# A change to a kernel

A Trainium2 kernel in Tile. Each change is traced through the code before it is run; then its result is given, and at the end why.

## The inputs

From the reference program:

~~~python
kernel_name = 'mk_decoder_preln_d1_seqx_r4_f050b2'
~~~

The reference program's inputs, by name, type and shape:

~~~text
x: float32 [2, 512, 1024]
ctx_4096: float32 [2, 1024, 1024]
L0_attn_w_in: float32 [2568, 1024]
L0_attn_conv_w: float32 [1536, 4]
L0_attn_conv_b: float32 [1536]
L0_attn_A_log: float32 [8]
L0_attn_D: float32 [8]
L0_attn_dt_bias: float32 [8]
L0_attn_w_out: float32 [1024, 1024]
L0_attn_ln1_w: float32 [1024]
L0_attn_ln2_w: float32 [1024]
L0_attn_gate_w: float32 [3584, 1024]
L0_attn_up_w: float32 [3584, 1024]
L0_attn_down_w: float32 [1024, 3584]
L0_xattn_x1_scale: float32 [1]
L0_xattn_x1_zp: float32 [1]
L0_xattn_x2_scale: float32 [1]
L0_xattn_x2_zp: float32 [1]
L0_ffn_w1: float32 [3584, 1024]
L0_ffn_mean_w1: float32 [3584, 1024]
L0_ffn_w2: float32 [1024, 3584]
L0_ffn_mean_w2: float32 [1024, 3584]
L0_ffn_w3: float32 [3584, 1024]
L0_ffn_mean_w3: float32 [3584, 1024]
~~~

## The kernel

This version passes the check below. Parts that the changes do not touch are left out, as marked.

~~~python
from contextlib import ExitStack
import numpy as np
import concourse.bass as bass
import concourse.bacc as bacc
import concourse.tile as tile
from concourse import mybir
from concourse.bass_utils import run_bass_kernel_spmd
from concourse.masks import make_identity
F32 = mybir.dt.float32
BF16 = mybir.dt.bfloat16
AF = mybir.ActivationFunctionType
ALU = mybir.AluOpType
AX = mybir.AxisListType
PSUM = bass.MemoryType.PSUM
P = 128
NB = 2
L = 512
D = 1024
KC = D // P
NT = NB * L // P
TPB = L // P
INTER = 3584
GW = 256
NG = INTER // GW
GS = GW // P
HEADS = 8
GROUPS = 2
HPG = HEADS // GROUPS
QMAX = 255.0
EPS = 1e-5
MID = 128.0
ROUND = 12582912.0
def decoder(ctx, tc, a, out):
# ... lines 34 to 40 stand in the diff
    for t in range(NT):
        if t % 2 == 0:
            pairs.append(xpool.tile([P, 2, D], F32, tag=f"x{t}", name=f"x{t}"))
        xt = pairs[-1][:, t % 2, :]
        nc.sync.dma_start(xt, a["x"][t * P : (t + 1) * P, :])
        xr.append(xt)
    ident = const.tile([P, P], F32, name="ident")
    make_identity(nc, ident)
    ones = const.tile([P, P], F32, name="ones")
    nc.gpsimd.memset(ones, 1.0)
    causal = const.tile([P, P], F32, name="causal")
    nc.gpsimd.memset(causal, 0.0)
    nc.gpsimd.affine_select(
# ... lines 54 to 60 stand in the diff
        nc.sync.dma_start(tl, src)
        return tl
    ln1 = load("ln1", [P, KC], a["ln1_w"])
    ln2 = load("ln2", [P, KC], a["ln2_w"])
    wdt = load("wdt", [P, KC, HEADS], a["w_dt"])
    convw = load("convw", [P, 12, 4], a["conv_w"])
    convb = load("convb", [P, 12], a["conv_b"])
    alog = load("alog", [P, HEADS], a["A_log"].partition_broadcast(P))
    dskip = load("dskip", [P, HEADS], a["D"].partition_broadcast(P))
    dtb = load("dtb", [P, HEADS], a["dt_bias"].partition_broadcast(P))
    quant = {n: load(n, [P, 1], a[n].partition_broadcast(P)) for n in ("x1_scale", "x1_zp", "x2_scale", "x2_zp")}
    def rsqrt_eps(name, v, scale=None):
        e = small.tile([P, 1], F32, tag="rs_e", name=f"{name}_e")
        if scale is None:
            nc.vector.tensor_scalar(e, v, EPS, None, ALU.add)
# ... lines 76 to 89 stand in the diff
        nc.scalar.activation(junk, src, AF.Square, accum_out=ss)
        return rsqrt_eps(name, ss, 1.0 / D)
    def to_feature_major(name, pool, src, dst, t, w=None, tag="tr"):
        c = (t % TPB) * P
        for half in range(2):
            ps = pool.tile([P, 4, P], F32, tag=tag, name=f"{name}_{t}_{half}")
            for i in range(4):
                k = half * 4 + i
                nc.tensor.transpose(ps[:, i, :], src[:, k * P : (k + 1) * P], ident)
# ... lines 99 to 107 stand in the diff
    for n in ("x1", "x2"):
        inv[n] = const.tile([P, 1], F32, name=f"inv_{n}")
        nc.vector.reciprocal(inv[n], quant[f"{n}_scale"])
        off[n] = const.tile([P, 1], F32, name=f"off_{n}")
        nc.vector.tensor_scalar(off[n], quant[f"{n}_zp"], -1.0, MID, ALU.mult, ALU.add)
    s12 = const.tile([P, 1], F32, name="s12")
    nc.vector.tensor_tensor(s12, quant["x1_scale"], quant["x2_scale"], ALU.mult)
    s12e = {}
    for n in ("x1", "x2"):
        s12e[n] = const.tile([P, 1], F32, name=f"s12e_{n}")
        nc.vector.tensor_tensor(s12e[n], s12, off[n], ALU.mult)
    de2 = const.tile([P, 1], F32, name="de2")
    nc.vector.tensor_scalar(de2, off["x2"], float(D), None, ALU.mult)
    ones16 = const.tile([P, P], BF16, name="ones16")
    nc.vector.memset(ones16, 1.0)
    def codes(out16, v):
        nc.vector.tensor_scalar(v, v, 0.0, ROUND, ALU.max, ALU.add)
        nc.vector.tensor_scalar(out16, v, ROUND + QMAX, ROUND + MID, ALU.min, ALU.subtract)
    def ctx_codes(b, i):
        v = cx.tile([P, 2 * D], F32, tag="v", name=f"ctx{b}{i}")
        src = a["ctx"][b, i * 2 * P : (i + 1) * 2 * P, :].rearrange("(k p) n -> p k n", p=P)
        nc.sync.dma_start(v.rearrange("p (k n) -> p k n", k=2), src)
        nc.scalar.activation(v, v, AF.Identity, bias=quant["x2_zp"], scale=inv["x2"])
# ... lines 131 to 326 stand in the diff
        wt = wp.tile(list(shape), F32, tag=tag, name=name)
        nc.sync.dma_start(wt, src)
        return wt
    def tiles_waited(**kw):
        return tc.tile_pool(reuse_waits="tile", **kw)
    A_SLOT = {1: 0, 2: 1, 4: 2, 5: 3, 6: 4, 7: 5, 3: 6}
    B_SLOT = {1: 0, 2: 1, 3: 2, 5: 3, 6: 4, 7: 5, 4: 6}
    def add(out_, x, y):
# ... lines 335 to 344 stand in the diff
            sub(b12[:, :, cs], b12[:, :, cs], b11[:, :, cs])
            sub(t2[:, :, cs], b22[:, :, cs], b12[:, :, cs])
            sub(t4[:, :, cs], b21[:, :, cs], t2[:, :, cs])
        return {1: b11, 2: b21, 3: b22, 4: t4, 5: b12, 6: t2, 7: t3}
    def weight_blocks(pool, name, w):
        a11, a12 = w[:, :4, :P], w[:, 4:, :P]
        a21, a22 = w[:, :4, P:], w[:, 4:, P:]
        s = pool.tile([P, 3, 4, P], F32, tag="s", name=f"{name}s")
        s2, s3, s4 = (s[:, i, :, :] for i in range(3))
        sub(s3, a11, a21)
        add(a21, a21, a22)
        sub(s2, a21, a11)
        sub(s4, a12, s2)
        return {1: a11, 2: a12, 3: s4, 4: a22, 5: a21, 6: s2, 7: s3}
    psum = ctx.enter_context(tiles_waited(name="bank", bufs=1, space=PSUM))
# ... lines 360 to 371 stand in the diff
                    start=not onto and k == 0, stop=k == 3, skip_group_check=onto,
                )
        def t(self, x):
            return self.pl["p1" if x == "p1" else "tmp"].tile([P, L], F32, tag="tmp", name=f"{self.name}{x}")
        def begin(self):
            self.mm("a", 1)
            self.p1 = self.t("p1")
            nc.scalar.copy(self.p1, self.banks["a"])
        def c11(self):
            self.mm("a", 2, True)
        def others(self, then=lambda: None):
            ps = self.banks
            u2, u3, c22 = (self.t(x) for x in ("u2", "u3", "c22"))
            self.mm("b", 6)
            add(u2, self.p1, ps["b"])
            self.mm("c", 5)
            self.mm("d", 4)
            self.mm("b", 7, True)
            add(u3, self.p1, ps["b"])
            add(c22, u3, ps["c"])
            then()
            add(u3, u3, ps["d"])
            self.mm("c", 3, True)
            add(u2, u2, ps["c"])
            return ps["a"], u2, u3, c22
        def whole(self):
            self.begin()
            return self.others(self.c11)
    def down_blocks(t8):
        b12, b11, b21, b22, t1, t2, t3, t4 = (t8[:, i, :] for i in range(8))
        sub(t3, b22, b12)
        sub(t1, b12, b11)
        sub(t2, b22, t1)
        sub(t4, b21, t2)
    def hidden_blocks(h):
        a11, a12, a22, a21, s2, s3, s4 = (h[:, i, :] for i in range(7))
        sub(s3, a11, a21)
# ... lines 409 to 414 stand in the diff
        return pl
    def first_products(name, act, pl, gw, uw):
# ... lines 417 to 423 stand in the diff
            p.c11()
        return both
    def gates(name, act, acts, g, pl, weights, side, begun):
        dram = [
# ... lines 428 to 434 stand in the diff
                    gate, up = begun
# ... lines 436 to 442 stand in the diff
                nc.sync.dma_start(dram[1][i], t8[:, 1:, :])
                gc = gate.others() if i == 0 else gate.whole()
                sg = [gate.t("s")] + list(gc[1:])
                for o, c in zip(sg, gc):
                    nc.scalar.activation(o, c, AF.Silu)
                side(i, pl["raw"])
                uc = up.others() if i == 0 else up.whole()
                h = pl["hp"].tile([P, 7, L], F32, tag="h", name=f"{name}h{i}")
                for slot, s_, u_ in zip((0, 3, 1, 2), sg, uc):
                    nc.vector.tensor_tensor(h[:, slot, :], s_, u_, ALU.mult)
# ... lines 453 to 462 left out
    H, Q = NG // 2, 256
    def down(name, dram, space, places, finish, work):
        with ExitStack() as g:
            ex = g.enter_context(tiles_waited(name=f"{name}ex", bufs=1))
            tmp = g.enter_context(tiles_waited(name=f"{name}ot", bufs=4))
            if space:
                g.enter_context(tiles_waited(name=f"{name}sk", bufs=1)).tile([P, space], F32, name=f"{name}sk")
            op = [g.enter_context(tiles_waited(name=f"{name}op{j}", bufs=1)) for j in range(12)]
            keep = ex.tile([P, 4, 2, Q], F32, tag="keep", name=f"{name}keep")
            for n, p in enumerate((1, 6, 2, 5, 3, 7, 4)):
                raw = {}
                for j, x in enumerate(("a11", "b11", "b22", "a22", "a21", "b12", "a12", "b21")):
                    dr, slot = (dram[0], A_SLOT[p]) if x[0] == "a" else (dram[1], B_SLOT[p])
# ... lines 476 to 479 left out
                for x in order:
                    tl, dr, slot, col = raw[x]
                    for c in range(H):
                        nc.sync.dma_start(tl[:, c, :], dr[c][:, slot, col * Q : col * Q + Q])
                a11, b11, b22, a22, a21, b12, a12, b21 = (v[0] for v in raw.values())
# ... lines 485 to 496 left out
                def t(x):
                    return tmp.tile([P, 2, Q], F32, tag="t", name=f"{name}{p}{x}")
                def use(th, dh, v):
                    def into(i, j, v):
                        d = pairs[2 * i + th][:, :, 512 * j + Q * dh : 512 * j + Q * dh + Q]
                        add(d, d, v)
                    u = keep[:, 2 * th + dh, :, :]
                    if p == 1:
                        nc.scalar.copy(u, v)
                        into(0, 0, v)
                    elif p in (6, 7):
                        add(u, u, v)
                        for ij in ((0, 1),) if p == 6 else ((1, 0), (1, 1)):
                            into(*ij, u)
                    else:
                        for ij in {2: ((0, 0),), 5: ((0, 1), (1, 1)), 3: ((0, 1),), 4: ((1, 0),)}[p]:
                            into(*ij, v)
# ... lines 514 to 549 left out
                work()
                if n:
                    mm("e", 7)
                add(v, v, ps["e"])
                use(1, 1, v)
                add(u2, u2, ps["e"])
                work()
                mm("d", 4)
                add(u2, u2, ps["d"])
                use(1, 0, u2)
                done(1)
                work()
    sums = const.tile([P, 3, NG], F32, name="sums")
# ... lines 563 to 568 stand in the diff
        t8 = pl["t8"].tile([P, 8, 512], F32, tag="t8", name=f"down{i}")
        nc.sync.dma_start(t8[:, :4, :], a["down_w"][i])
        return gw, uw, t8
    def ffn_pair(wp, n, i, why):
        return [
            flat(load_w(wp, tag, a[x][i], f"{why}{x}{i}", (P, 4, 512) if n == "w2" else (P, KC, GW)))
            for tag, x in (("raw", n), ("base", f"mean_{n}"))
        ]
    def abs_sums(i, wp):
        for j, (n, _) in enumerate(FFN):
# ... lines 579 to 584 stand in the diff
    acts = ExitStack()
    x3T = [acts.enter_context(tc.tile_pool(name="x3a", bufs=1, side="right", reuse_waits="tile")).tile([P, KC, L], F32, name="x3T0")]
    turn = [0]
    class psx:
        @staticmethod
        def tile(shape, _, tag, name):
            turn[0] += 1
            return bank((3, 5, 7)[turn[0] % 3], name, shape)
    q = ExitStack()
    xp = q.enter_context(tc.tile_pool(name="xp", bufs=1, side="right", reuse_waits="tile"))
    tot = const.tile([P, 3], F32, name="tot")
    coeff = const.tile([P, 3], F32, name="coeff")
    def find_coeff():
        nc.vector.tensor_reduce(tot, sums, AX.X, ALU.add)
        ps = psx.tile([P, 512], F32, tag="x", name="cps2")
        nc.tensor.matmul(ps[:, 0:3], ones, tot, start=True, stop=True)
        nc.vector.tensor_scalar(coeff, ps[:, 0:3], 1.0 / (INTER * D), None, ALU.mult)
    def normalized(name, out_, src, mul=None, plus=None):
        mv, rstd = layernorm_stats(name, src)
        b = small.tile([P, 1], F32, tag="nb", name=f"{name}b")
        if mul is not None:
            sc = small.tile([P, 1], F32, tag="nsc", name=f"{name}sc")
            nc.vector.tensor_tensor(sc, rstd, mul, ALU.mult)
            rstd = sc
# ... lines 609 to 611 left out
        nc.scalar.activation(out_, src, AF.Identity, bias=b, scale=rstd)
    class Context:
        def __init__(self, b):
            self.b = b
# ... lines 616 to 622 left out
        def column(self, half):
            hs = slice(half * 512, half * 512 + 512)
            ps = psx.tile([P, 512], F32, tag="x", name=f"cs{self.b}{half}")
# ... lines 626 to 629 left out
            n = xp.tile([P, D], F32, tag="ra", bufs=2, name=f"q{t}")
            normalized(f"q{t}", n, xr[t], inv["x1"], quant["x1_zp"])
            codes(n, n)
            junk = xp.tile([P, D], BF16, tag="rb", name=f"qj{t}")
            rs = small.tile([P, 1], F32, tag="ss", name=f"q_rs{t}")
            nc.scalar.activation(junk, n, AF.Copy, accum_out=rs)
            nc.vector.tensor_tensor(rs, rs, s12e["x2"], ALU.mult)
# ... lines 637 to 649 left out
            n = xp.tile([P, D], F32, tag="ra", bufs=2, name=f"f{t}")
# ... lines 651 to 673 left out
        for _ in range(2):
# ... lines 675 to 677 left out
    x3T.append(acts.enter_context(tiles_waited(name="x3b", bufs=1)).tile([P, KC, L], F32, name="x3T1"))
    g = ExitStack()
    pl = open_pools(g, "f", ("p1", "sp", "w", "ap", "hp", "raw"))
# ... lines 681 to 698 left out
    first = first_products("f", x3T, pl, *begun)
# ... lines 700 to 709 left out
def kernel(**inputs):
# ... lines 711 to 713 left out
    def out_groups(w):
        blocks = w.T.reshape(NG, GS, P, 2, 512).transpose(0, 2, 1, 3, 4).reshape(NG, P, 4, 512)
        return blocks[:, :, [1, 0, 2, 3], :]
    w_in = f["w_in"]
# ... lines 718 to 725 left out
    laid = {
        "x": f["x"].reshape(NB * L, D),
        "ctx": f["ctx_4096"],
        "w_in": np.concatenate(order).reshape(GROUPS, 5, GW, KC, P).transpose(0, 1, 4, 3, 2),
        "w_dt": w_in[2560:].reshape(HEADS, KC, P).transpose(2, 1, 0),
        "conv_w": f["conv_w"].reshape(12, P, 4).transpose(1, 0, 2),
        "conv_b": f["conv_b"].reshape(12, P).T,
        "ln1_w": f["ln1_w"].reshape(KC, P).T,
        "ln2_w": f["ln2_w"].reshape(KC, P).T,
        "w_out": f["w_out"].T,
        "down_w": out_groups(f["down_w"]),
        "w2": out_groups(f["w2"]),
        "mean_w2": out_groups(f["mean_w2"]),
    }
    for n in ("gate_w", "up_w", "w1", "mean_w1", "w3", "mean_w3"):
# ... lines 741 to 747 stand in the diff
        arrays[f"in_{n}"] = v
        args[n] = nc.dram_tensor(f"in_{n}", v.shape, mybir.dt.from_np(v.dtype), kind="ExternalInput").ap()
    out = nc.dram_tensor("out_x", (NB * L, D), F32, kind="ExternalOutput").ap()
    with tile.TileContext(nc) as tc:
        with ExitStack() as ctx:
            decoder(ctx, tc, args, out)
    r = run_bass_kernel_spmd(nc, [arrays], core_ids=[0])
    return r.results[0]["out_x"].reshape(NB, L, D)
~~~

## The check

Each version is built for the chip and then run in the instruction-level simulator with its race detector on. The run must end, and the outputs must be finite and agree with the reference within bounds. A version can fail by a data race, a semaphore race, a deadlock, NaN or inf, wrong values, a read of memory that it has not written, or a refusal by the build. The simulator fills memory that was never written with NaN and refuses most reads of bytes that still belong to an earlier tile. Tile gives a tile its slot at its first write; tiles of one tag take their slots in the order in which the code first writes them, while other ready work may be reordered; a deadlock over slots is found when the kernel is built.

## Change 1, to the kernel above

~~~diff
--- before.py
+++ after.py
@@ -34,7 +34,7 @@
     nc = tc.nc
     const = ctx.enter_context(tc.tile_pool(name="const", bufs=1))
     xpool = ctx.enter_context(tc.tile_pool(name="xres", bufs=1))
-    small = ctx.enter_context(tc.tile_pool(name="small", bufs=4))
+    small = ctx.enter_context(tc.tile_pool(name="small", bufs=3))
     acts = ExitStack()
     actp = acts.enter_context(tc.tile_pool(name="actT", bufs=2))
     xr, pairs = [], []
@@ -54,7 +54,7 @@
         out=causal, in_=causal, compare_op=ALU.is_ge, fill=-1e30, base=0,
         pattern=[[1, P]], channel_multiplier=-1,
     )
-    mhalf = const.tile([P, 1], F32, name="mhalf")
+    mhalf = const.tile([P, 2], F32, name="mhalf")
     nc.gpsimd.memset(mhalf, -0.5)
     def load(name, shape, src):
         tl = const.tile(shape, F32, name=name)
@@ -76,14 +76,17 @@
         else:
             nc.vector.tensor_scalar(e, v, scale, EPS, ALU.mult, ALU.add)
         r = small.tile([P, 1], F32, tag="rs_r", name=f"{name}_r")
-        nc.gpsimd.tensor_tensor(r, e, mhalf, ALU.pow)
+        nc.gpsimd.tensor_tensor(r, e, mhalf[:, 0:1], ALU.pow)
         return r
-    def layernorm_stats(name, src):
+    def moments(name, src):
         st = small.tile([P, 2, 6], F32, tag="bn_s", name=f"{name}_st")
         for i in range(2):
             nc.vector.bn_stats(st[:, i, :], src[:, i * 512 : (i + 1) * 512])
         mv = small.tile([P, 2], F32, tag="bn_a", name=f"{name}_mv")
         nc.vector.bn_aggr(mv, st.rearrange("p a b -> p (a b)"))
+        return mv
+    def layernorm_stats(name, src):
+        mv = moments(name, src)
         return mv, rsqrt_eps(name, mv[:, 1:2])
     def rms_scale(name, src, junk):
         ss = small.tile([P, 1], F32, tag="ss", name=f"{name}_ss")
@@ -99,9 +102,12 @@
             d = dst[:, half * 4 : half * 4 + 4, c : c + P]
             if w is None:
                 nc.scalar.copy(d, ps)
+            elif half == 0:
+                wb = w[:, :4].unsqueeze(2).to_broadcast([P, 4, P])
+                nc.vector.tensor_tensor(d, ps, wb, ALU.mult)
             else:
-                wb = w[:, half * 4 : half * 4 + 4].unsqueeze(2).to_broadcast([P, 4, P])
-                nc.vector.tensor_tensor(d, ps, wb, ALU.mult)
+                for i in range(4):
+                    nc.scalar.activation(d[:, i, :], ps[:, i, :], AF.Identity, scale=w[:, 4 + i : 5 + i])
     def act_tiles(name):
         return [actp.tile([P, KC, L], F32, tag="act", name=f"{name}{b}") for b in range(NB)]
     inv, off = {}, {}
@@ -131,196 +137,6 @@
         c16 = cx.tile([P, 2 * D], BF16, tag="c", name=f"cc{b}{i}")
         codes(c16, v)
         nc.sync.dma_start(c2d[b][:, 2 * i : 2 * i + 2, :], c16.rearrange("p (k n) -> p k n", k=2))
-    c2d = [tc.dram_tile([P, KC, D], BF16, name=f"c2d{b}") for b in range(NB)]
-    stats = const.tile([P, NT, 2], F32, name="stats")
-    with ExitStack() as m:
-        wa = m.enter_context(tc.tile_pool(name="wa", bufs=4))
-        rows = m.enter_context(tc.tile_pool(name="rows", bufs=2))
-        zp = m.enter_context(tc.tile_pool(name="z", bufs=4))
-        scan = ExitStack()
-        cp = scan.enter_context(tc.tile_pool(name="C", bufs=2))
-        xb = scan.enter_context(tc.tile_pool(name="xb", bufs=2))
-        wk = scan.enter_context(tc.tile_pool(name="work", bufs=2))
-        dtp = scan.enter_context(tc.tile_pool(name="dt", bufs=1))
-        ps2 = m.enter_context(tc.tile_pool(name="ps2", bufs=2, space=PSUM))
-        ps1 = m.enter_context(tc.tile_pool(name="ps1", bufs=1, space=PSUM))
-        h1T = act_tiles("h1T")
-        for t in range(NT):
-            mv, rstd = layernorm_stats(f"ln1_{t}", xr[t])
-            nc.vector.tensor_copy(stats[:, t, 0:1], mv[:, 0:1])
-            nc.vector.tensor_copy(stats[:, t, 1:2], rstd)
-            hid = rows.tile([P, D], F32, tag="ra", name=f"hid{t}")
-            nc.vector.tensor_scalar(hid, xr[t], stats[:, t, 0:1], stats[:, t, 1:2], ALU.subtract, ALU.mult)
-            h1 = rows.tile([P, D], F32, tag="rb", bufs=1, name=f"h1_{t}")
-            rr = rms_scale(f"rms1_{t}", hid, h1)
-            nc.vector.tensor_scalar(h1, hid, rr, None, ALU.mult)
-            to_feature_major("h1T", ps2, h1, h1T[t // TPB], t, ln1)
-        dps = ps1.tile([P, NT, HEADS], F32, tag="cb", name="dps")
-        for t in range(NT):
-            c = (t % TPB) * P
-            for k in range(KC):
-                nc.tensor.matmul(
-                    dps[:, t, :], h1T[t // TPB][:, k, c : c + P], wdt[:, k, :],
-                    start=(k == 0), stop=(k == KC - 1),
-                )
-        NC = NT * HEADS
-        def dtile(name):
-            return dtp.tile([P, NT, HEADS], F32, name=name)
-        dv, de, du, dr, dt, da, cs = (dtile(n) for n in ("dv", "de", "du", "dr", "dt", "da", "cs"))
-        nc.vector.tensor_tensor(dv, dps, dtb.unsqueeze(1).to_broadcast([P, NT, HEADS]), ALU.add)
-        nc.vector.scalar_tensor_tensor(de, dv, -1.0, dv, ALU.mult, ALU.min)
-        nc.scalar.activation(de, de, AF.Exp)
-        nc.vector.tensor_scalar(du, de, 1.0, None, ALU.add)
-        nc.scalar.activation(dt, du, AF.Ln)
-        nc.vector.reciprocal(dr, du)
-        nc.vector.tensor_scalar(du, du, -1.0, None, ALU.add)
-        nc.vector.tensor_tensor(de, de, du, ALU.subtract)
-        nc.vector.tensor_tensor(de, de, dr, ALU.mult)
-        nc.vector.tensor_tensor(dt, dt, de, ALU.add)
-        nc.vector.tensor_scalar(dv, dv, 0.0, None, ALU.max)
-        nc.vector.tensor_tensor(dt, dt, dv, ALU.add)
-        aneg = const.tile([P, HEADS], F32, name="aneg")
-        nc.scalar.activation(aneg, alog, AF.Exp)
-        nc.vector.tensor_scalar(aneg, aneg, -1.0, None, ALU.mult)
-        nc.vector.tensor_tensor(da, dt, aneg.unsqueeze(1).to_broadcast([P, NT, HEADS]), ALU.mult)
-        aps = ps2.tile([P, 4, P], F32, tag="tr", name="aps")
-        nc.tensor.transpose(aps[:NC, 0, :], da.rearrange("p t h -> p (t h)"), ident)
-        csr = dtp.tile([NC, P], F32, name="csr")
-        nc.vector.tensor_tensor_scan(csr, ones[:NC, :], aps[:NC, 0, :], 0.0, ALU.mult, ALU.add)
-        cps = ps2.tile([P, 4, P], F32, tag="tr", name="cps")
-        nc.tensor.transpose(cps[:, 0, :NC], csr, ident[:NC, :NC])
-        nc.vector.tensor_copy(cs.rearrange("p t h -> p (t h)"), cps[:, 0, :NC])
-        def project(g):
-            w = []
-            for i in range(5):
-                wt = wa.tile([P, KC, GW], F32, tag="w", name=f"win{g}_{i}")
-                nc.sync.dma_start(wt, a["w_in"][g, i])
-                w.append(wt)
-            got = [dict(), dict()]
-            for b in range(NB):
-                got[b]["x"] = xb.tile([P, L], F32, tag="x", name=f"mx{g}{b}")
-                got[b]["B"] = xb.tile([P, L], F32, tag="B", name=f"mB{g}{b}")
-                got[b]["C"] = cp.tile([P, HPG, L], F32, tag="C", name=f"mC{g}{b}")
-                got[b]["z"] = zp.tile([P, HPG, L], F32, tag="z", name=f"mz{g}{b}")
-            for j in range(10):
-                wt = w[j // 2][:, :, (j % 2) * P : (j % 2 + 1) * P]
-                for b in range(NB):
-                    ps = ps2.tile([P, L], F32, tag="proj", name=f"pj{g}_{j}_{b}")
-                    for k in range(KC):
-                        nc.tensor.matmul(ps, wt[:, k, :], h1T[b][:, k, :], start=(k == 0), stop=(k == KC - 1))
-                    o = got[b]
-                    if j >= 6:
-                        nc.scalar.activation(o["z"][:, j - 6, :], ps, AF.Silu)
-                        continue
-                    ch = g if j == 0 else 2 + g if j == 1 else 4 + HPG * g + j - 2
-                    dst = o["x"] if j == 0 else o["B"] if j == 1 else o["C"][:, j - 2, :]
-                    acc = wk.tile([P, L], F32, tag="tmp", bufs=4, name=f"acc{g}_{j}_{b}")
-                    nc.vector.tensor_scalar(acc, ps, convw[:, ch, 3:4], convb[:, ch : ch + 1], ALU.mult, ALU.add)
-                    for s in range(1, 4):
-                        nc.vector.scalar_tensor_tensor(
-                            acc[:, s:], ps[:, : L - s], convw[:, ch, 3 - s : 4 - s], acc[:, s:], ALU.mult, ALU.add
-                        )
-                    nc.scalar.activation(dst, acc, AF.Silu)
-                    if j < 2:
-                        key = "xt" if j == 0 else "Bt"
-                        o[key] = xb.tile([P, TPB, P], F32, tag=key, name=f"m{key}{g}{b}")
-                        tp = ps2.tile([P, 4, P], F32, tag="tr", name=f"tp{g}_{j}_{b}")
-                        for c in range(TPB):
-                            nc.tensor.transpose(tp[:, c, :], dst[:, c * P : (c + 1) * P], ident)
-                        nc.scalar.copy(o[key], tp)
-            return got
-        def scan_chunk(g, b, c, o, state):
-            t = b * TPB + c
-            h0 = HPG * g
-            cols = slice(c * P, (c + 1) * P)
-            nm = f"{g}{b}{c}"
-            rep = wk.tile([P, HPG, P], F32, tag="tmp", bufs=4, name=f"rep{nm}")
-            nc.gpsimd.tensor_copy(rep, cs[:, t, h0 : h0 + HPG].unsqueeze(2).to_broadcast([P, HPG, P]))
-            csb = ps2.tile([P, HPG, P], F32, tag="tr", name=f"csb{nm}")
-            for h in range(HPG):
-                nc.tensor.transpose(csb[:, h, :], rep[:, h, :], ident)
-            dec = wk.tile([P, HPG, P], F32, tag="dec", name=f"dec{nm}")
-            for h in range(HPG):
-                nc.vector.scalar_tensor_tensor(
-                    dec[:, h, :], csb[:, h, :], cs[:, t, h0 + h : h0 + h + 1], causal, ALU.subtract, ALU.min
-                )
-            nc.scalar.activation(dec, dec, AF.Exp)
-            nc.gpsimd.tensor_tensor(
-                dec, dec, dt[:, t, h0 : h0 + HPG].unsqueeze(2).to_broadcast([P, HPG, P]), ALU.mult
-            )
-            cb = ps1.tile([P, HPG, P], F32, tag="cb", name=f"cb{nm}")
-            nc.tensor.matmul(cb, o["B"][:, cols], o["C"][:, :, cols], start=True, stop=True)
-            att = wk.tile([P, HPG, P], F32, tag="att", name=f"att{nm}")
-            nc.vector.tensor_tensor(att, dec, cb, ALU.mult)
-            y = ps2.tile([P, HPG, P], F32, tag="y", name=f"y{nm}")
-            nc.tensor.matmul(y, o["xt"][:, c, :], att, start=True, stop=(c == 0))
-            if c > 0:
-                grow = wk.tile([P, HPG, P], F32, tag="grow", name=f"grow{nm}")
-                nc.scalar.activation(grow, csb, AF.Exp)
-                chunk = small.tile([P, HPG], F32, tag="chunk", name=f"chunk{nm}")
-                nc.vector.tensor_copy(chunk, grow[:, :, P - 1])
-                nc.gpsimd.tensor_tensor(grow, o["C"][:, :, cols], grow, ALU.mult)
-                for h in range(HPG):
-                    nc.tensor.matmul(y[:, h, :], state[:, h, :], grow[:, h, :], start=False, stop=(h == HPG - 1))
-            if c < TPB - 1:
-                xs = wk.tile([P, HPG, P], F32, tag="tmp", bufs=4, name=f"xs{nm}")
-                nc.gpsimd.tensor_tensor(
-                    xs, o["xt"][:, c, :].unsqueeze(1).to_broadcast([P, HPG, P]),
-                    dec[:, :, P - 1 : P].to_broadcast([P, HPG, P]), ALU.mult,
-                )
-                st = ps1.tile([P, HPG, P], F32, tag="st", name=f"st{nm}")
-                nc.tensor.matmul(st, o["Bt"][:, c, :], xs, start=True, stop=True)
-                new = wk.tile([P, HPG, P], F32, tag=f"state{b}", name=f"state{nm}")
-                if c == 0:
-                    nc.vector.tensor_copy(new, st)
-                else:
-                    for h in range(HPG):
-                        nc.vector.scalar_tensor_tensor(
-                            new[:, h, :], state[:, h, :], chunk[:, h : h + 1], st[:, h, :], ALU.mult, ALU.add
-                        )
-                state = new
-            ys = wk.tile([P, HPG, P], F32, tag="tmp", bufs=4, name=f"ys{nm}")
-            for h in range(HPG):
-                nc.vector.scalar_tensor_tensor(
-                    ys[:, h, :], o["x"][:, cols], dskip[:, h0 + h : h0 + h + 1], y[:, h, :], ALU.mult, ALU.add
-                )
-            nc.gpsimd.tensor_tensor(o["z"][:, :, cols], o["z"][:, :, cols], ys, ALU.mult)
-            return state
-        yT = []
-        for g in range(GROUPS):
-            o = project(g)
-            states = [None, None]
-            for c in range(TPB):
-                for b in range(NB):
-                    states[b] = scan_chunk(g, b, c, o[b], states[b])
-            yT.append([o[b]["z"] for b in range(NB)])
-        scan.close()
-        wo = []
-        for i in range(4):
-            wt = wa.tile([P, 2, D], F32, tag="w", name=f"wout{i}")
-            nc.sync.dma_start(wt, a["w_out"][i * 2 * P : (i + 1) * 2 * P, :].rearrange("(k p) n -> p k n", p=P))
-            wo.append(wt)
-        h2T = act_tiles("h2T")
-        cx = m.enter_context(tc.tile_pool(name="cx", bufs=2))
-        for t in range(NT):
-            b, c = t // TPB, (t % TPB) * P
-            h = rows.tile([P, D], F32, tag="ra", name=f"h{t}")
-            nc.vector.tensor_scalar(h, xr[t], stats[:, t, 0:1], stats[:, t, 1:2], ALU.subtract, ALU.mult)
-            for half in range(2):
-                hs = slice(half * 512, half * 512 + 512)
-                ps = ps2.tile([P, 512], F32, tag="proj", name=f"op{t}_{half}")
-                for j in range(KC):
-                    nc.tensor.matmul(
-                        ps, yT[j // HPG][b][:, j % HPG, c : c + P], wo[j // 2][:, j % 2, hs],
-                        start=(j == 0), stop=(j == KC - 1),
-                    )
-                nc.vector.tensor_tensor(h[:, hs], h[:, hs], ps, ALU.add)
-            nc.gpsimd.tensor_tensor(xr[t], xr[t], h, ALU.add)
-            h2 = rows.tile([P, D], F32, tag="rb", bufs=1, name=f"h2_{t}")
-            rr = rms_scale(f"rms2_{t}", h, h2)
-            nc.vector.tensor_scalar(h2, h, rr, None, ALU.mult)
-            to_feature_major("h2T", ps2, h2, h2T[b], t, ln2)
-            ctx_codes(t // 4, t % 4)
     def flat(tl):
         return tl.rearrange("p a b -> p (a b)")
     def load_w(wp, tag, src, name, shape=(P, KC, GW)):
@@ -335,10 +151,10 @@
         nc.vector.tensor_tensor(out_, x, y, ALU.add)
     def sub(out_, x, y):
         nc.vector.tensor_tensor(out_, x, y, ALU.subtract)
-    def act_blocks(pool, name, act):
+    def act_blocks(name, act, tiles):
         b11, b21 = act[0][:, :4, :], act[0][:, 4:, :]
         b12, b22 = act[1][:, :4, :], act[1][:, 4:, :]
-        t2, t3, t4 = (pool.tile([P, 4, L], F32, tag=f"t{i}", name=f"{name}t{i}") for i in (2, 3, 4))
+        t2, t3, t4 = tiles
         for c in range(TPB):
             cs = slice(c * P, c * P + P)
             sub(t3[:, :, cs], b22[:, :, cs], b12[:, :, cs])
@@ -360,12 +176,12 @@
     def bank(k, name, shape=(P, 512)):
         return psum.tile(list(shape), F32, tag=f"k{k}", name=name)
     class BlockProduct:
-        def __init__(self, odd, pl, name, A, B):
-            self.odd, self.pl, self.name, self.A, self.B = odd, pl, name, A, B
+        def __init__(self, places, pl, name, A, B):
+            self.places, self.pl, self.name, self.A, self.B = places, pl, name, A, B
             self.banks = {}
         def mm(self, x, i, onto=False):
             if x not in self.banks:
-                self.banks[x] = bank(2 * "abcd".index(x) + self.odd, f"{self.name}{x}")
+                self.banks[x] = bank(self.places["abcd".index(x)], f"{self.name}{x}")
             for k in range(4):
                 nc.tensor.matmul(
                     self.banks[x], self.A[i][:, k, :], self.B[i][:, k, :],
@@ -409,6 +225,291 @@
         add(a21, a21, a22)
         sub(s2, a21, a11)
         sub(s4, a12, s2)
+    c2d = [tc.dram_tile([P, KC, D], BF16, name=f"c2d{b}") for b in range(NB)]
+    norm1 = const.tile([P, NT, 2], F32, name="norm1")
+    with ExitStack() as m:
+        zp = m.enter_context(tiles_waited(name="z", bufs=4))
+        rows = m.enter_context(tiles_waited(name="rows", bufs=3))
+        scan, proj = ExitStack(), ExitStack()
+        right = dict(side="right")
+        cp = scan.enter_context(tiles_waited(name="C", bufs=2, **right))
+        xb = scan.enter_context(tiles_waited(name="xb", bufs=2, **right))
+        wk = scan.enter_context(tiles_waited(name="work", bufs=2, **right))
+        dtp = scan.enter_context(tiles_waited(name="dt", bufs=1, **right))
+        wa = proj.enter_context(tiles_waited(name="wa", bufs=3))
+        sp = proj.enter_context(tiles_waited(name="wsum", bufs=2))
+        pl = {
+            "p1": proj.enter_context(tiles_waited(name="wp1", bufs=2)),
+            "tmp": proj.enter_context(tiles_waited(name="wtmp", bufs=3)),
+        }
+        turn = [0]
+        class trans:
+            places = (6, 7)
+            @classmethod
+            def tile(cls, shape, _, tag, name):
+                turn[0] += 1
+                return bank(cls.places[turn[0] % len(cls.places)], name, shape)
+        def load_win(g, i):
+            return load_w(wa, "w", a["w_in"][g, i], f"win{g}_{i}")
+        h1T = act_tiles("h1T")
+        dps = bank(3, "dps", (P, NT, HEADS))
+        def first_norm(t):
+            mv = moments(f"ln1_{t}", xr[t])
+            e = small.tile([P, 2], F32, tag="e2", name=f"e2_{t}")
+            nc.vector.tensor_scalar(e[:, 0:1], mv[:, 1:2], EPS, None, ALU.add)
+            nc.vector.scalar_tensor_tensor(e[:, 1:2], e[:, 0:1], EPS, mv[:, 1:2], ALU.mult, ALU.add)
+            r = small.tile([P, 2], F32, tag="r2", name=f"r2_{t}")
+            nc.gpsimd.tensor_tensor(r, e, mhalf, ALU.pow)
+            nb = small.tile([P, 1], F32, tag="nb", name=f"nb1_{t}")
+            nc.vector.scalar_tensor_tensor(nb, mv[:, 0:1], -1.0, r[:, 1:2], ALU.mult, ALU.mult)
+            h1 = rows.tile([P, D], F32, tag="ra", name=f"h1_{t}")
+            nc.scalar.activation(h1, xr[t], AF.Identity, bias=nb, scale=r[:, 1:2])
+            to_feature_major("h1T", trans, h1, h1T[t // TPB], t, ln1)
+            nc.vector.tensor_copy(norm1[:, t, 0:1], r[:, 0:1])
+            nc.vector.scalar_tensor_tensor(norm1[:, t, 1:2], mv[:, 0:1], -1.0, r[:, 0:1], ALU.mult, ALU.mult)
+        def dt_product(t):
+            c = (t % TPB) * P
+            for k in range(KC):
+                nc.tensor.matmul(
+                    dps[:, t, :], h1T[t // TPB][:, k, c : c + P], wdt[:, k, :], start=(k == 0), stop=(k == KC - 1)
+                )
+        for t in range(TPB):
+            first_norm(t)
+        halves = {1: h1T[0][:, :4, :], 2: h1T[0][:, 4:, :]}
+        blocks = []
+        for i, top in enumerate((0, 4, 5)):
+            w = load_win(0, i)
+            blocks.append(BlockProduct((top, 1, 2, 3), pl, f"p0{i}", weight_blocks(sp, f"p0{i}", w), halves))
+            if i == 0:
+                for t in range(TPB):
+                    dt_product(t)
+            if i < 2:
+                blocks[i].begin()
+                blocks[i].c11()
+        for t in range(TPB, NT):
+            first_norm(t)
+            dt_product(t)
+        places = [xpool.tile([P, 2, D], F32, tag=f"x{t}", name=f"h1t{t}") for t in (0, 2, 4)]
+        B1 = act_blocks("h1", h1T, [x.rearrange("p a (b c) -> p (a b) c", b=2) for x in places])
+        NC = NT * HEADS
+        def dtile(name):
+            return dtp.tile([P, NT, HEADS], F32, name=name)
+        dv, de, du, dr, dt, da, cs = (dtile(n) for n in ("dv", "de", "du", "dr", "dt", "da", "cs"))
+        def time_steps():
+            nc.vector.tensor_tensor(dv, dps, dtb.unsqueeze(1).to_broadcast([P, NT, HEADS]), ALU.add)
+            nc.vector.scalar_tensor_tensor(de, dv, -1.0, dv, ALU.mult, ALU.min)
+            nc.scalar.activation(de, de, AF.Exp)
+            nc.vector.tensor_scalar(du, de, 1.0, None, ALU.add)
+            nc.scalar.activation(dt, du, AF.Ln)
+            nc.vector.reciprocal(dr, du)
+            nc.vector.tensor_scalar(du, du, -1.0, None, ALU.add)
+            nc.vector.tensor_tensor(de, de, du, ALU.subtract)
+            nc.vector.tensor_tensor(de, de, dr, ALU.mult)
+            nc.vector.tensor_tensor(dt, dt, de, ALU.add)
+            nc.vector.tensor_scalar(dv, dv, 0.0, None, ALU.max)
+            nc.vector.tensor_tensor(dt, dt, dv, ALU.add)
+            aneg = const.tile([P, HEADS], F32, name="aneg")
+            nc.scalar.activation(aneg, alog, AF.Exp)
+            nc.vector.tensor_scalar(aneg, aneg, -1.0, None, ALU.mult)
+            nc.vector.tensor_tensor(da, dt, aneg.unsqueeze(1).to_broadcast([P, NT, HEADS]), ALU.mult)
+            aps = bank(6, "aps", (P, 4, P))
+            nc.tensor.transpose(aps[:NC, 0, :], da.rearrange("p t h -> p (t h)"), ident)
+            csr = dtp.tile([NC, P], F32, name="csr")
+            nc.vector.tensor_tensor_scan(csr, ones[:NC, :], aps[:NC, 0, :], 0.0, ALU.mult, ALU.add)
+            cps = bank(7, "cps", (P, 4, P))
+            nc.tensor.transpose(cps[:, 0, :NC], csr, ident[:NC, :NC])
+            nc.vector.tensor_copy(cs.rearrange("p t h -> p (t h)"), cps[:, 0, :NC])
+        got = [[dict(), dict()] for _ in range(GROUPS)]
+        def room(o, n, nm):
+            if n not in o:
+                pool, shape = {"x": (xb, [P, L]), "B": (xb, [P, L]), "C": (cp, [P, HPG, L]), "z": (zp, [P, HPG, L])}[n]
+                o[n] = pool.tile(shape, F32, tag=n, name=f"m{n}{nm}")
+            return o[n]
+        def projected(g, i, block):
+            block.B = B1
+            four = block.others() if block.banks else block.whole()
+            if i < 3:
+                c11 = block.t("c11")
+                nc.scalar.copy(c11, four[0])
+                four = (c11,) + four[1:]
+            for j, b, src in ((0, 0, four[0]), (1, 1, four[3]), (1, 0, four[2]), (0, 1, four[1])):
+                o, nm = got[g][b], f"{g}{b}"
+                if i >= 3:
+                    nc.scalar.activation(room(o, "z", nm)[:, 2 * (i - 3) + j, :], src, AF.Silu)
+                    continue
+                ch = (g, 2 + g)[j] if i == 0 else 4 + HPG * g + 2 * (i - 1) + j
+                dst = room(o, "xB"[j], nm) if i == 0 else room(o, "C", nm)[:, 2 * (i - 1) + j, :]
+                acc = wk.tile([P, L], F32, tag="tmp", bufs=4, name=f"acc{g}_{i}{j}_{b}")
+                nc.vector.tensor_scalar(acc, src, convw[:, ch, 3:4], convb[:, ch : ch + 1], ALU.mult, ALU.add)
+                for s in range(1, 4):
+                    nc.vector.scalar_tensor_tensor(
+                        acc[:, s:], src[:, : L - s], convw[:, ch, 3 - s : 4 - s], acc[:, s:], ALU.mult, ALU.add
+                    )
+                nc.scalar.activation(dst, acc, AF.Silu)
+                if i == 0:
+                    key = ("xt", "Bt")[j]
+                    o[key] = xb.tile([P, TPB, P], F32, tag=key, name=f"m{key}{nm}")
+                    tp = bank(4, f"tp{g}_{j}_{b}", (P, TPB, P))
+                    for c in range(TPB):
+                        nc.tensor.transpose(tp[:, c, :], dst[:, c * P : (c + 1) * P], ident)
+                    nc.scalar.copy(o[key], tp)
+        def project(g, *tiles):
+            for i in tiles:
+                w = load_win(g, i)
+                A = weight_blocks(sp, f"p{g}{i}", w)
+                projected(g, i, BlockProduct((0, 1, 2, 3), pl, f"p{g}{i}", A, B1))
+        def scan_chunk(g, b, c, o, state):
+            t = b * TPB + c
+            h0 = HPG * g
+            cols = slice(c * P, (c + 1) * P)
+            nm = f"{g}{b}{c}"
+            csb = bank(4, f"csb{nm}", (P, HPG, P))
+            for h in range(HPG):
+                nc.tensor.transpose(csb[:, h, :], cs[:, t, h0 + h : h0 + h + 1].to_broadcast([P, P]), ident)
+            dec = wk.tile([P, HPG, P], F32, tag="dec", name=f"dec{nm}")
+            for h in range(HPG):
+                nc.vector.scalar_tensor_tensor(
+                    dec[:, h, :], csb[:, h, :], cs[:, t, h0 + h : h0 + h + 1], causal, ALU.subtract, ALU.min
+                )
+            nc.scalar.activation(dec, dec, AF.Exp)
+            if c > 0:
+                grow = wk.tile([P, HPG, P], F32, tag="grow", name=f"grow{nm}")
+                nc.scalar.activation(grow, csb, AF.Exp)
+                chunk = small.tile([P, HPG], F32, tag="chunk", name=f"chunk{nm}")
+                nc.vector.tensor_copy(chunk, grow[:, :, P - 1])
+                nc.gpsimd.tensor_tensor(grow, o["C"][:, :, cols], grow, ALU.mult)
+            cb = bank(6, f"cb{nm}", (P, HPG, P))
+            nc.tensor.matmul(cb, o["B"][:, cols], o["C"][:, :, cols], start=True, stop=True)
+            att = wk.tile([P, HPG, P], F32, tag="att", name=f"att{nm}")
+            for h in range(HPG):
+                nc.vector.scalar_tensor_tensor(
+                    att[:, h, :], dec[:, h, :], dt[:, t, h0 + h : h0 + h + 1], cb[:, h, :], ALU.mult, ALU.mult
+                )
+            y = bank(5, f"y{nm}", (P, HPG, P))
+            nc.tensor.matmul(y, o["xt"][:, c, :], att, start=True, stop=(c == 0))
+            if c > 0:
+                for h in range(HPG):
+                    nc.tensor.matmul(y[:, h, :], state[:, h, :], grow[:, h, :], start=False, stop=(h == HPG - 1))
+            if c < TPB - 1:
+                end = small.tile([P, HPG], F32, tag="end", name=f"end{nm}")
+                nc.vector.tensor_tensor(end, dec[:, :, P - 1], dt[:, t, h0 : h0 + HPG], ALU.mult)
+                xs = wk.tile([P, HPG, P], F32, tag="tmp", bufs=4, name=f"xs{nm}")
+                for h in range(HPG):
+                    nc.scalar.activation(xs[:, h, :], o["xt"][:, c, :], AF.Identity, scale=end[:, h : h + 1])
+                st = bank(7, f"st{nm}", (P, HPG, P))
+                nc.tensor.matmul(st, o["Bt"][:, c, :], xs, start=True, stop=True)
+                new = wk.tile([P, HPG, P], F32, tag=f"state{b}", name=f"state{nm}")
+                if c == 0:
+                    nc.vector.tensor_copy(new, st)
+                else:
+                    for h in range(HPG):
+                        nc.vector.scalar_tensor_tensor(
+                            new[:, h, :], state[:, h, :], chunk[:, h : h + 1], st[:, h, :], ALU.mult, ALU.add
+                        )
+                state = new
+            ys = wk.tile([P, HPG, P], F32, tag="tmp", bufs=4, name=f"ys{nm}")
+            for h in range(HPG):
+                nc.vector.scalar_tensor_tensor(
+                    ys[:, h, :], o["x"][:, cols], dskip[:, h0 + h : h0 + h + 1], y[:, h, :], ALU.mult, ALU.add
+                )
+            nc.gpsimd.tensor_tensor(o["z"][:, :, cols], o["z"][:, :, cols], ys, ALU.mult)
+            return state
+        def scanned(g):
+            states = [None, None]
+            for c in range(TPB):
+                for b in range(NB):
+                    states[b] = scan_chunk(g, b, c, got[g][b], states[b])
+        for i in range(3):
+            projected(0, i, blocks[i])
+            if i == 0:
+                time_steps()
+        project(0, 3, 4)
+        scanned(0)
+        project(1, 3, 4, 0, 1, 2)
+        proj.close()
+        scanned(1)
+        o = m.enter_context(tiles_waited(name="wout", bufs=1))
+        wo = [[None, None], [None, None]]
+        for i, j in ((0, 0), (1, 1), (0, 1), (1, 0)):
+            wo[i][j] = o.tile([P, 4, 512], F32, tag=f"w{i}{j}", name=f"wout{i}{j}")
+            src = a["w_out"][i * 512 : i * 512 + 512, j * 512 : j * 512 + 512].rearrange("(k p) n -> p k n", p=P)
+            nc.sync.dma_start(wo[i][j], src)
+        s2, t2 = (o.tile([P, 4, 512], F32, tag=x, name=x) for x in ("os2", "ot2"))
+        kw = actp.tile([P, KC, L], F32, tag="act", name="kw")
+        keep, more = kw[:, :4, :], kw[:, 4:, :]
+        (b11, b12), (b21, b22) = wo
+        a11, a12, a21, a22 = (got[g][b]["z"] for b, g in ((0, 0), (0, 1), (1, 0), (1, 1)))
+        A = {1: a11, 2: a12, 3: s2, 4: a22, 5: a11, 6: s2, 7: a21}
+        B = {1: b11, 2: b21, 3: b22, 4: t2, 5: b11, 6: t2, 7: b12}
+        for t in range(NT):
+            if t % 2 == 0:
+                pairs[t // 2] = xpool.tile([P, 2, D], F32, tag=f"x{t}", name=f"hid{t}")
+            xr[t] = pairs[t // 2][:, t % 2, :]
+            nc.sync.dma_start(xr[t], a["x"][t * P : (t + 1) * P, :])
+            nc.scalar.activation(xr[t], xr[t], AF.Identity, bias=norm1[:, t, 1:2], scale=norm1[:, t, 0:1])
+        h2T = []
+        def tokens(fn, out_, x, y):
+            for c in range(TPB):
+                cs_ = slice(c * P, c * P + P)
+                fn(out_[:, :, cs_], x[:, :, cs_], y[:, :, cs_])
+        count = [0]
+        def out_product(p, use):
+            for t in range(TPB):
+                ps = bank(count[0] % 4, f"op{p}_{t}")
+                count[0] += 1
+                for k in range(4):
+                    nc.tensor.matmul(
+                        ps, A[p][:, k, t * P : t * P + P], B[p][:, k, :], start=(k == 0), stop=(k == 3)
+                    )
+                use(t, ps)
+        def into(t, i, j, v):
+            d = xr[TPB * i + t][:, 512 * j : 512 * j + 512]
+            add(d, d, v)
+        def finish(t):
+            b = t // TPB
+            if t % TPB == 0:
+                h2T.append(actp.tile([P, KC, L], F32, tag="act", name=f"h2T{b}"))
+            h2 = rows.tile([P, D], F32, tag="ra", name=f"h2_{t}")
+            rr = rms_scale(f"rms2_{t}", xr[t], h2)
+            nc.scalar.activation(h2, xr[t], AF.Identity, scale=rr)
+            to_feature_major("h2T", trans, h2, h2T[b], t, ln2)
+            x = rows.tile([P, D], F32, tag="ra", name=f"xa{t}")
+            nc.sync.dma_start(x, a["x"][t * P : (t + 1) * P, :])
+            nc.gpsimd.tensor_tensor(xr[t], xr[t], x, ALU.add)
+        def use1(t, ps):
+            nc.scalar.copy(keep[:, t, :], ps)
+            into(t, 0, 0, ps)
+        def use6(t, ps):
+            add(keep[:, t, :], keep[:, t, :], ps)
+            add(more[:, t, :], more[:, t, :], ps)
+            into(t, 0, 1, keep[:, t, :])
+            into(t, 1, 0, more[:, t, :])
+            into(t, 1, 1, more[:, t, :])
+        def use5(t, ps):
+            into(t, 0, 1, ps)
+            into(t, 1, 1, ps)
+        def use3(t, ps):
+            into(t, 0, 1, ps)
+            finish(t)
+        def use4(t, ps):
+            into(t, 1, 0, ps)
+            finish(TPB + t)
+        sub(b12, b22, b12)
+        add(t2, b12, b11)
+        tokens(sub, a21, a11, a21)
+        out_product(1, use1)
+        out_product(7, lambda t, ps: add(more[:, t, :], keep[:, t, :], ps))
+        sub(b11, b22, t2)
+        tokens(sub, s2, a22, a21)
+        tokens(add, a11, s2, a11)
+        out_product(2, lambda t, ps: into(t, 0, 0, ps))
+        out_product(6, use6)
+        sub(t2, b21, t2)
+        tokens(sub, s2, a12, s2)
+        out_product(5, use5)
+        out_product(3, use3)
+        out_product(4, use4)
+        scan.close()
     POOLS = dict(t8=1, w=2, raw=2, ap=1, sp=2, hp=1, tmp=7, p1=2)
     def open_pools(g, name, names):
         pl = {x: g.enter_context(tiles_waited(name=f"{name}{x}", bufs=POOLS[x])) for x in names}
@@ -417,7 +518,7 @@
         first = {1: act[0][:, :4, :], 2: act[0][:, 4:, :]}
         both = []
         for odd, (x, w) in enumerate((("g", gw), ("u", uw))):
-            both.append(BlockProduct(odd, pl, f"{name}{x}0", weight_blocks(pl["sp"], f"{name}{x}0", w), first))
+            both.append(BlockProduct((odd, 2 + odd, 4 + odd, 6 + odd), pl, f"{name}{x}0", weight_blocks(pl["sp"], f"{name}{x}0", w), first))
         for p in both:
             p.begin()
         for p in both:
@@ -428,7 +529,7 @@
             [tc.dram_tile([P, 7, 512], F32, name=f"{name}{x}d{i}") for i in range(NG)] for x in ("h", "w")
         ]
         with g:
-            B = act_blocks(pl["ap"], name, act)
+            B = act_blocks(name, act, [pl["ap"].tile([P, 4, L], F32, tag=f"t{i}", name=f"{name}t{i}") for i in (2, 3, 4)])
             for i in range(NG):
                 gw, uw, t8 = weights(i)
                 if i == 0:
@@ -436,7 +537,10 @@
                     gate.B = up.B = B
                 else:
                     gate, up = (
-                        BlockProduct(odd, pl, f"{name}{x}{i}", weight_blocks(pl["sp"], f"{name}{x}{i}", w), B)
+                        BlockProduct(
+                            (odd, 2 + odd, 4 + odd, 6 + odd), pl, f"{name}{x}{i}",
+                            weight_blocks(pl["sp"], f"{name}{x}{i}", w), B,
+                        )
                         for odd, (x, w) in enumerate((("g", gw), ("u", uw)))
                     )
                 down_blocks(t8)
@@ -563,6 +667,7 @@
     FFN = (("w1", "mean_w1"), ("w3", "mean_w3"), ("w2", "mean_w2"))
     g = ExitStack()
     pl = open_pools(g, "m", ("t8", "w", "raw", "ap", "sp", "hp", "tmp", "p1"))
+    cx = g.enter_context(tiles_waited(name="cx", bufs=1))
     def mlp_weights(i):
         gw = load_w(pl["w"], "w", a["gate_w"][i], f"gate{i}")
         uw = load_w(pl["w"], "w", a["up_w"][i], f"up{i}")
@@ -579,6 +684,8 @@
             w, base = ffn_pair(wp, n, i, "s")
             nc.gpsimd.tensor_tensor(w, w, base, ALU.subtract)
             nc.scalar.activation(w, w, AF.Abs, accum_out=sums[:, j, i : i + 1])
+        if i < KC:
+            ctx_codes(i // 4, i % 4)
     loaded = [mlp_weights(0)]
     begun = first_products("m", h2T, pl, *loaded[0][:2])
     dram = gates("m", h2T, acts, g, pl, lambda i: loaded.pop() if loaded else mlp_weights(i), abs_sums, begun)
@@ -741,7 +848,7 @@
         laid[n] = in_groups(f[n])
     for n in ("A_log", "D", "dt_bias", "x1_scale", "x1_zp", "x2_scale", "x2_zp"):
         laid[n] = f[n]
-    nc = bacc.Bacc("TRN2", target_bir_lowering=False, num_devices=1, dynamic_dma_scratch_size=2048)
+    nc = bacc.Bacc("TRN2", target_bir_lowering=False, num_devices=1, dynamic_dma_scratch_size=1024)
     arrays, args = {}, {}
     for n, v in laid.items():
         v = np.ascontiguousarray(v)
~~~

### Trace

1. Hunks in order.
- `small` bufs 4 to 3; `mhalf` becomes [P,2]; `moments` split out.
- `to_feature_major`: half 1 is scaled by four ScalarE activations.
- Old mixer removed, with PSUM pools `ps1`, `ps2`.
- `act_blocks` takes its tiles; `BlockProduct` takes `places`.
- New mixer: banks `k0`..`k7`, tags `x0`,`x2`,`x4` reused, `kw` on tag `act`, Winograd `w_in` and `w_out`.
- MLP places `(odd, 2+odd, 4+odd, 6+odd)`, equal to the old formula.
- `cx` bufs 1, `ctx_codes` moved into `abs_sums`; scratch 2048 to 1024.

2. First norm. hid has mean 0 and mean square var/(var+EPS), so the joint scale is 1/sqrt(var + EPS(var+EPS)); `e[:, 1:2]` = `e0*EPS + var` matches. `norm1` holds `r[:,0]` and -mean·`r[:,0]`, which rebuilds hid later. `mhalf` is fully memset, and the `pow` has SBUF operands only. `scale=w[:, 4+i:5+i]` is per partition, and the partition is the feature, as in the `ln1` layout.

3. Does bank `k3` deadlock? `dps` is written by `dt_product` 0..7 and read in `time_steps`, which the code calls after `projected(0, 0)`; there `mm("d", 4)` takes `k3`, one slot. `time_steps` needs `dps`, then `aps` (`k6`) and `cps` (`k7`). Earlier holders of these are the `trans` tiles, released by the copies into `h1T`. Only the `dv` line reads `dps`, and it depends on nothing in block 0; ready work may be reordered, so no cycle. Each `dps[:, t, :]` group ends before the next `start`, which clears bits only, per the Trainium skill, "PSUM — Partial Sum Buffer".

4. Does bank `k4` deadlock? Block 1 (`top` 4) writes `k4` in `begin()`; its last reader is `nc.scalar.copy(c11, four[0])` in `projected(0, 1)`. `tp = bank(4, ...)` in `projected(0, 0)` is written later in code and waits for that copy. The copy needs a `wtmp` slot (3 slots, tag `tmp`). First-write order: block 0 u2, u3, c22, c11; block 1 u2, u3, c22, c11.
- Block 0 c11 is the fourth tile while u2, u3, c22 hold all slots. In code order c11 is written before any of them is read by the conv. It waits for a release. u2 is finished by `add(u2, u2, ps["c"])` and last read by the conv for (0,1), the fourth item of the loop.
- That conv writes `acc`, tag `tmp` of `wk`, bufs 4. The `acc` tiles are first written in code order: item 1 (src c11), item 2 (c22), item 3 (u3), item 4 (u2).
- Item 1's `tensor_scalar(acc, src, ...)` reads c11. Items 2, 3, 4 must first write their `acc` after item 1 does.
- u2, u3, c22 are read only there: `four = (c11,) + four[1:]`, then the conv lines. Their release needs items 2..4.
- Cycle: c11 needs a `wtmp` slot; the slots need items 2..4; these follow item 1's `acc` write; that needs c11.

5. Test of step 4. Is the pool right? `t()` uses `self.pl["p1" if x == "p1" else "tmp"]`; `"c11"` is not `"p1"`, so `pl["tmp"]` = `wtmp`, `bufs=3`. Could c11 take a slot before the others? `ps["a"]` is ready early, since `c11()` ran in the prologue, but same-tag tiles are first written in code order: `add(u2, ...)`, `add(u3, ...)`, `add(c22, ...)`, then the copy. Three writes fill three slots. Does any of the three die early? u3 is read by `add(c22, u3, ps["c"])`, then updated and returned as `four[2]`; u2 as `four[1]`; c22 as `four[3]`. All three live into the conv loop. For comparison the MLP has `tmp=7`: gate u2, u3, c22, s plus up u2, u3, c22, exactly its live count. Here four are live against three. The only way out is one of items 2 to 4 running before item 1, and the shared tag `tmp` on `acc` forbids it. Both tiles named `tmp` lie in different pools, `wtmp` and `work`; each has its own order, and the cycle crosses them. The cycle stands on the printed lines, at the first `projected(0, 0, blocks[0])`. For i >= 3 no c11 is made and three slots suffice.

6. Other slots. `places` take `x0`,`x2`,`x4` after `first_norm` has read those pairs, and `hid` takes them after the last B1 product. `wa` 3 holds the three early weights; `wsum` 2 makes block 2's `s` wait on block 0's products 6, 4, 7, 3, behind step 4's region but not on c11. `kw` needs an `h1T` slot, free after projection. `h2T0` takes the other slot in `use3`; `h2T1` waits for `kw`, whose last reader is `use6`, earlier. `rows` 3 holds `h2` and `xa` per token. No further cycle found.

7. Projection values. A11, A12 are output columns 0..127 with k halves; B columns are batches. `four` = (C11, C12, C21, C22) gives (j,b) = (0,0), (0,1), (1,0), (1,1), matching the loop tuple. `ch` and `z` index agree with old j = 2i + j. `t4` = b21 − t2 fits `add(u3, u3, ps["d"])`.

8. Scan. `att` = dec·dt·cb and `end` = dec[last]·dt reproduce the old folded `dec`. `csb` is read by VectorE and ScalarE in one bank, which Tile serializes. The transpose input `.to_broadcast([P, P])` has step 0; the Trainium skill does not say whether TensorE accepts it, so a refusal while tracing remains possible.

9. Output product. b12 becomes T3 = B22−B12; `t2` = B22−B12+B11 = T2; b11 becomes B12−B11 = T1 after P1; a21 becomes S3; `s2` = A22−S3 = A21+A22−A11 = S2; a11 becomes S1. keep = P1+P6, more = P1+P7+P6. C11 = P1+P2, C12 = keep+P5+P3, C21 = more + A22(B21−T2), C22 = more+P5. All correct, and `finish` adds x after the rms reads.

10. Space and the rest. Projection phase in KiB per partition: xres 32, actT 32, z 32, rows 12, C 16, xb 16, work 8+4·3+8 = 28, dt about 2.3, wa 24, wsum 12, wp1 4, wtmp 6, const about 3: near 219.5 against 223 after the scratch cut. After `proj.close()` 46 go and `wout` brings 48. The byte sum needs padding; it appears to fit narrowly, which explains `bufs=3` on `wtmp`. `c2d` is written for i = 0..7, (0,0)..(1,3), before the context stage; its readers are left out.

11. Weighing. The values check out. The slot cycle of steps 4 and 5 holds on every schedule under the same-tag write order and would be found at build. A refusal over the broadcast transpose or space is possible and could come earlier, but is not shown. The forecast is a deadlock.

Verdict before the run: it deadlocks (chance of passing: 30 in 100).

### Result

The version deadlocked.

~~~text
DeadlockException: Deadlock detected!
Tile hid2_1974 (needed by I-1975, InstDMACopy from kernel.py::448) is waiting for a slot of tag 'x2' of pool 'xres' (bufs=1); all of that tag's slots are held by h1t2_532.
Tile hid0_1969 (needed by I-1970, InstDMACopy from kernel.py::448) is waiting for a slot of tag 'x0' of pool 'xres' (bufs=1); all of that tag's slots are held by h1t0_531.
Tile hid4_1979 (needed by I-1980, InstDMACopy from kernel.py::448) is waiting for a slot of tag 'x4' of pool 'xres' (bufs=1); all of that tag's slots are held by h1t4_533.
Tile p00c11_588 (needed by I-589, InstTensorCopy from kernel.py::333) is waiting for a slot of tag 'tmp' of pool 'wtmp' (bufs=3); all of that tag's slots are held by p00c22_559, p00u2_557, p00u3_558.
Tile p03s_798 (needed by I-799, InstTensorTensor from kernel.py::153) is waiting for a slot of tag 's' of pool 'wsum' (bufs=2); all of that tag's slots are held by p01s_352, p02s_370.
Tile p02b_738 (needed by I-739, InstMatmult from kernel.py::186) is waiting for a slot of tag 'k1' of pool 'bank' (bufs=1); all of that tag's slots are held by p01b_672.
Tile p02c_744 (needed by I-745, InstMatmult from kernel.py::186) is waiting for a slot of tag 'k2' of pool 'bank' (bufs=1); all of that tag's slots are held by p01c_678.
Tile p02d_749 (needed by I-750, InstMatmult from kernel.py::186) is waiting for a slot of tag 'k3' of pool 'bank' (bufs=1); all of that tag's slots are held by p01d_683.
Tile win1_3_1244 (needed by I-1245, InstDMACopy from kernel.py::144) is waiting for a slot of tag 'w' of pool 'wa' (bufs=3); all of that tag's slots are held by win0_2_368, win0_3_796, win0_4_851.
Tile p03a_803 (needed by I-804, InstMatmult from kernel.py::186) is waiting for a slot of tag 'k0' of pool 'bank' (bufs=1); all of that tag's slots are held by p00a_339.
If the tiles on a line above must be live at the same time, raise bufs= for their tag or give some of them another tag.
  line 858, in kernel: with tile.TileContext(nc) as tc:
~~~

## Trying a fix

Steps 4 and 5 found this fault: `p00c11_588` waits for tag `tmp` of `wtmp` (bufs=3), whose slots `p00u2_557`, `p00u3_558` and `p00c22_559` hold. The other lines queue behind it. One repair is to supply the fourth slot, since all four quarters reach the convolution.

~~~diff
--- before.py
+++ after.py
@@ -241,5 +241,5 @@
         pl = {
             "p1": proj.enter_context(tiles_waited(name="wp1", bufs=2)),
-            "tmp": proj.enter_context(tiles_waited(name="wtmp", bufs=3)),
+            "tmp": proj.enter_context(tiles_waited(name="wtmp", bufs=4)),
         }
         turn = [0]
~~~

With four slots `c11` is written, the four convolutions run, and each releases its quarter to the next block. The cost is 2 KiB per partition: the projection pools on the left grow from 46 to 48 KiB, exactly what `wout` takes in their place later, so the peak should not rise. About 222.5 of 223 KiB is narrow. The values traced correctly; a later cycle or a fault over the broadcast transpose remains the main risk. Chance of passing: 84 in 100.

The patched version passed the check.

The run confirms that a fourth slot ends the deadlock and that the pools fit; it does not confirm the figure of 222.5 of 223 KiB, which rests on an assumed limit. Step 10's own sum plus 2 KiB gives about 221.5 KiB, not 222.5. The patched version was not run on a chip. The patch cures the fault and adds no order. It gives up 2 KiB per partition while `wtmp` is open. A separate tag for `c11` with one slot would cost the same.

## Why change 1 failed

The deciding rule is the check's: tiles of one tag are first written in code order. It makes the `acc` of item 1, which reads `c11`, come before the `acc` of the items that release the other three quarters. The message does not name this link; it is the likely closing edge. Before the change the projections went straight from PSUM into `acc`, with no `c11`, and the MLP, which makes none either, has `tmp=7` for its own seven tiles.

On a chip. The build stops while the instructions are being ordered, so no program exists and nothing reaches a chip.

The trace in hindsight. Steps 4 and 5 decided it.

- Step 4, "read only there", is false: `add(c22, u3, ps["c"])` and the in-place adds also read `u3` and `u2`. The conv lines are the last readers.
- Step 6, "products 6, 4, 7, 3", is false: `s` feeds 6, 7 and 3; product 4 reads `a22` in `w`.
- Step 4 left the `k4` question open; the patched version keeps those lines and passes, so it is no second fault.
- Step 10 rested on a guessed limit of 223, and its sum omits the `small` pool. Its remark that space explains `bufs=3` is false: a fourth slot only brings the projection pools to the 48 KiB that `wout` takes later, and the patched version fits.
- The patched version settles for the builder and simulator the broadcast transpose (step 8) and the space (step 10).

To carry over. When a change adds a tile through a shared helper such as `t()`, or gives that helper a smaller pool, count the tiles of that pool and tag that are live at the new tile's first write against `bufs`. If they exceed it, check whether the last readers of the tiles that hold the slots must follow the new tile, through its data or through a write order such as that of another tag.
